# Transformer layer: cross-attention, relative-position self-attention, ternary-weight feed-forward

A Trainium2 kernel in raw Bass, and a series of changes to it. Each change is traced through the code, then its result is given.

The kernel first folds the cross-attention projection weights into combined matrices: TensorE transposes and multiplies them in PSUM, and ScalarE copies the pieces into SBUF. VectorE and GpSimd normalise the rows of `x`, TensorE turns them, and `fold` forms the query side that is scored against context tiles in a pipelined loop over pairs of batches. A later dense phase runs row tile by row tile through self-attention with relative positions and a feed-forward block with ternary weights. Each engine has its own instruction stream, and counted semaphores such as `query_weights_ps`, `query_weights_out`, `yT_out` and `vec_ready` order the accesses to shared SBUF carvings and PSUM banks. `u_ps` and `max_ps` each fill one bank and are reused by many steps.

## The inputs

The reference program's inputs, by name, type and shape:

~~~text
x: float32 [16, 64, 512]
ctx_768: float32 [16, 1601, 384]
L0_xattn_ln1_g: float32 [512]
L0_xattn_ln1_b: float32 [512]
L0_xattn_ln2_g: float32 [384]
L0_xattn_ln2_b: float32 [384]
L0_xattn_Wq: float32 [512, 512]
L0_xattn_bq: float32 [512]
L0_xattn_Wk: float32 [384, 512]
L0_xattn_bk: float32 [512]
L0_xattn_Wv: float32 [384, 512]
L0_xattn_bv: float32 [512]
L0_xattn_Wo: float32 [512, 512]
L0_xattn_bo: float32 [512]
L0_attn_Wq: float32 [512, 512]
L0_attn_bq: float32 [512]
L0_attn_Wk: float32 [512, 512]
L0_attn_bk: float32 [512]
L0_attn_Wv: float32 [512, 512]
L0_attn_bv: float32 [512]
L0_attn_Wo: float32 [512, 512]
L0_attn_bo: float32 [512]
L0_attn_rel_emb: float32 [1023, 32]
L0_ffn_W1: float32 [2048, 512]
L0_ffn_b1: float32 [2048]
L0_ffn_W2: float32 [512, 2048]
L0_ffn_b2: float32 [512]
~~~

## The kernel

This version passes the check below. Parts that the changes do not touch are left out, as marked.

~~~python
from contextlib import ExitStack
import concourse.bass as bass
from concourse import mybir
F32 = mybir.dt.float32
F16 = mybir.dt.float16
BF16 = mybir.dt.bfloat16
ALU = mybir.AluOpType
ACT = mybir.ActivationFunctionType
AX = mybir.AxisListType
P = 128
def build_program(nc, A, out):
    B, L, D = A["x"].shape
    _, S, DC = A["ctx_768"].shape
    E = A["L0_xattn_Wq"].shape[1]
    ROWS = B * L
    NT = ROWS // P
    KD, KC, KE = D // P, DC // P, E // P
    FT = S // P
    TAIL = S - FT * P
    NJ = FT + 1
    NP = B // 2
    CH = 4
    NCH = (NJ + CH - 1) // CH
    NL = (NJ + 1) // 2
    LEAD = 5
    NK = FT * P + TAIL
    SCALE = float(E) ** -0.5
    EPS = 1e-5
    ctx = ExitStack()
    with ctx:
        def sb(name, shape, dt=F32):
            return ctx.enter_context(nc.sbuf_tensor(name, shape, dt))
        def sem(name):
            return ctx.enter_context(nc.semaphore(name))
        bank = [ctx.enter_context(nc.psum_tensor(f"bank{i}", [P, 512], F32)) for i in range(2)]
        s_ps = ctx.enter_context(nc.psum_tensor("s_ps", [P, 2048], F32))
        scores_ps = [s_ps[:, 0:1024], s_ps[:, 1024:2048]]
        u_ps = ctx.enter_context(nc.psum_tensor("u_ps", [P, 512], F32))
        max_ps = ctx.enter_context(nc.psum_tensor("max_ps", [P, 512], F32))
        ones_f = sb("ones_f", [P, P])
        ident_f = sb("ident_f", [P, P])
        ident_h = sb("ident_h", [P, P], F16)
        minus_half = sb("minus_half", [P, 16])
        x_sb = sb("x_sb", [P, NT, D])
        VEC = {}
        rows = 0
        for key, n in (("xattn_ln1_g", KD), ("xattn_ln1_b", KD), ("xattn_bq", KE), ("xattn_bk", KE),
                       ("xattn_ln2_g", KC), ("xattn_ln2_b", KC), ("xattn_bv", KE), ("attn_bq", KD),
                       ("attn_bk", KD), ("ffn_b1", A["L0_ffn_b1"].shape[0] // P)):
            VEC[key] = (rows, n)
            rows += n
        NVEC = rows
        vec = sb("vec", [P, NVEC])
        vec_s = sb("vec_s", [P, NVEC])
        def cols(key, c):
            return vec_s[:, VEC[key][0] + c:VEC[key][0] + c + 1]
        def col(key, c):
            return vec[:, VEC[key][0] + c:VEC[key][0] + c + 1]
        yT_all = sb("yT_all", [P, KD, ROWS])
        cT = yT_all[:, 0:KC, :]
        t_vec = sb("t_vec", [P, KE])
        u_const = sb("u_const", [P, KC])
        c_const = sb("c_const", [P, 1])
        cq = sb("cq", [P, NT])
        sv_vec = sb("sv_vec", [P, KE])
        AREA = 174 * 1024 - 64
        area = sb("area", [P, AREA // 4])
        def carve(at, shape, dt=F32):
# ... lines 69 to 74 left out
            v = v if dt == F32 else v.bitcast(dt)
            if len(shape) > 2:
                letters = "abcde"[:len(shape) - 1]
                v = v.rearrange(f"p ({' '.join(letters)}) -> p {' '.join(letters)}", **{l: n for l, n in zip(letters[1:], shape[2:])})
            return v, at + (size + 3) // 4 * 4
# ... lines 80 to 82 left out
        wqT, at = carve(at, [P, KE, D])
        wkT, at = carve(at, [P, KE, DC + 1])
        wqk, at = carve(at, [P, KD, DC + 1])
        xwo, _ = carve(0, [P, KE, D])
        xwv, _ = carve(KD * E * 4, [P, KC, E])
        wvT, _ = carve((KD + KC) * E * 4, [P, KE, DC])
        DENSE_KEPT = at
        vec_rows, _ = carve(at, [NVEC, P])
        xwvo, at = carve(at, [P, KC, D])
        ln_st, ln_at = carve(at, [P, NT, 6])
# ... lines 93 to 97 left out
        F = A["L0_ffn_b1"].shape[0]
        KF = F // P
        H = D // A["L0_attn_rel_emb"].shape[1]
        DH = D // H
        HC = P // DH
        HP = H // 2
        REL = 2 * L
        MAXP = (A["L0_attn_rel_emb"].shape[0] + 1) // 2
# ... lines 106 to 112 left out
        DENSE_BIG = at
        WPIECE = 4 * F // 4
        wsum_raw, _ = carve(0, [P, 4, WPIECE])
        def pair(shape, dt=F32):
            nonlocal at
            v0, at = carve(at, shape, dt)
            v1, at = carve(at, shape, dt)
            return [v0, v1]
        a_sb, at = carve(at, [P, KC, ROWS])
        raw = pair([P, 2, NJ, DC])
        y, _ = carve(at - 2 * NJ * DC * 4, [P, NT, D])
        xT = pair([P, 2, KC, CH * P])
        yw, _ = carve(at - 2 * KC * CH * P * 4, [P, D])
        pb, at = carve(at, [P, NK])
        NS = 2 * NJ
# ... lines 128 to 140 left out
        NSLOT = ROWS // P
# ... lines 142 to 145 left out
        awo, at = carve(at, [P, KD, D])
        cnat, at = carve(at, [P, DC])
        assert at <= DENSE_KEPT
        at = DENSE_BIG
# ... lines 150 to 181 left out
        def sm(a, n=1):
            return small[:, a:a + n]
        STAT1, MV1, VE1, RS1, STAT2, MV2, VE2, RS2 = 0, 6, 8, 9, 10, 16, 18, 19
        WSUM, WSCALE, WTHR, WNTHR, BMAX, FS, FINV, BEXP = 56, 28, 30, 32, 39, 40, 41, 42
        ksc = sm(48, KD)
        skew = nc.dram_tensor("skew", (P, H * REL), F32, kind="Internal").ap()
# ... lines 188 to 219 left out
        OUT_S = 3 * KE
        OUT_T = OUT_S + KE
        OUT_C = OUT_T + KD + 2
        XVO_TURNED, XVO_ROW = KE, KE + KC + 1
        WO_OUT = KE
        EXTRA = {j: ("fold", j) for j in range(KC)}
        EXTRA |= {KC + i: ("xvo", i) for i in range(XVO_ROW + 1)}
        PT_USES = [(k, q, g) for k in range(NP + 2) for q, g in ((k - 1, 0), (k - 2, NCH), (k - 1, 1), (k - 1, 2), (k - 1, 3))
                   if 0 <= q < NP]
        PT_COUNT = {(q, g): i for i, (k, q, g) in enumerate(PT_USES)}
        FBANK = [wr, ww, wr, ww]
        TURN_AT = [{"k": [0], "relative": [1, 2], "values": [3]},
                   {"scores": [4], "xattn_o": [5], "y_turn": [6], "q": [7], "k": [8], "relative": [9], "att_turn": [10, 11],
                    "values": [12], "att_values": [13], "att_o": [14, 15]}]
        W_BUF = [0, 1, 2, 3, 0, 1, 0, 1]
        W_BEFORE = {4: 0, 5: 1, 6: 4, 7: 5}
        NW = 8
        def w_piece(i):
            if i < NW // 2:
                return A["L0_ffn_W1"].rearrange("(c p) e -> p c e", p=P)[:, 4 * i:4 * i + 4, :]
            return A["L0_ffn_W2"].rearrange("(c p) e -> p c e", p=P)[:, i - 4:i - 3, :]
        def at_least(eng, semaphore, value):
            if not (isinstance(value, int) and value <= 0):
                eng.wait_ge(semaphore, value)
        def stat_at(u, j):
            return 8 * (j // CH) + CH * u + j % CH if j < FT else 2 * FT + u
        POOL_NORMS = 2 * (NJ - NCH + 1)
        def wait_alone(eng, semaphore, value):
            eng.wait_ge(s["ident_ready"], 1)
            eng.wait_ge(semaphore, value)
        out_rows = out.rearrange("b l d -> (b l) d")
        def rows(t):
            return slice(t * P, (t + 1) * P) if isinstance(t, int) else bass.ds(t * P, P)
        def tile(t):
            return x_sb[:, t, :] if isinstance(t, int) else x_sb[:, bass.ds(t, 1), :].squeeze(1)
# ... lines 255 to 265 left out
        def _(sp):
            sp.dma_start(wk[:, :, :], A["L0_xattn_Wk"].rearrange("(c p) e -> p c e", p=P)).then_inc(s["wk_loaded"], 16)
            sp.dma_start(wq[:, :, :], A["L0_xattn_Wq"].rearrange("(c p) e -> p c e", p=P)).then_inc(s["wq_loaded"], 16)
            for key, (r, n) in VEC.items():
                sp.dma_start(vec_rows[r:r + n, :], A["L0_" + key].rearrange("(c p) -> c p", p=P)).then_inc(s["vec_loaded"], 16)
            for t in range(NT):
                sp.dma_start(x_sb[:, t, :], A["x"].rearrange("b l d -> (b l) d")[t * P:(t + 1) * P, :]).then_inc(x_loaded[t // (NT // 2)], 16)
# ... lines 273 to 280 left out
            def load_next(p, k):
                sp.wait_ge(s["tile_weighted"], NJ * (p - 2) + min(2 * k + 2, NJ))
                load_pair(p, k)
            for k in range(NL):
                load_pair(0, k)
            sp.wait_ge(s["query_weights_ps"], 2 * KE + KD + 4)
            sp.dma_start(xwv, A["L0_xattn_Wv"].rearrange("(c p) e -> p c e", p=P)).then_inc(s["xvo_loaded"], 16)
            sp.dma_start(xwo, A["L0_xattn_Wo"].rearrange("(c p) e -> p c e", p=P)).then_inc(s["xvo_loaded"], 16)
# ... lines 289 to 292 left out
            def load_for_sum(i):
                if i >= 4:
                    sp.wait_ge(s["wsum_done"], 2 * (i - 3))
                src = w_piece(i)
                sp.dma_start(wsum_raw[:, i % 4, :].rearrange("p (c e) -> p c e", c=src.shape[1]), src).then_inc(wsum_loaded[i % 4], 16)
# ... lines 298 to 312 left out
            for dst, key in ((awq, "attn_Wq"), (awk, "attn_Wk"), (awv, "attn_Wv"), (awo, "attn_Wo")):
                sp.dma_start(dst, A["L0_" + key].rearrange("(c p) e -> p c e", p=P)).then_inc(s["dense_loaded"], 16)
            sp.wait_ge(s["pt_taken"], len(PT_USES))
            def load_w(i):
                if i in W_BEFORE:
                    sp.wait_ge(s["ternary_done"], W_BEFORE[i] + 1)
                src = w_piece(i)
                sp.dma_start(wraw[W_BUF[i]].rearrange("p (c e) -> p c e", c=src.shape[1]), src).then_inc(wraw_loaded[W_BUF[i]], 16)
# ... lines 321 to 329 left out
            def skew_store(t):
                at_least(sp, s["radd_done"], t)
                sp.wait_ge(s["relative_taken"], HC * (t + 1))
                sp.dma_start(skew, gs.rearrange("p h r -> p (h r)")).then_inc(s["skew_stored"], 16)
            def skew_load(t):
                sp.wait_ge(s["skew_stored"], 16 * (t + 1))
                for v in range(2):
                    src = bass.AP(tensor=skew.tensor, offset=v * L * H * REL + L - 1, ap=[[H * REL - 1, L], [REL, H], [1, L]])
                    sp.dma_start(rsk[v * L:(v + 1) * L, :, :], src).then_inc(s["skew_loaded"], 16)
            def store(t):
                wait_alone(sp, s["out_ready"], t + 1)
                sp.dma_start(out_rows[rows(t), :], ot).then_inc(s["stored"], 16)
# ... lines 342 to 353 left out
        def _(pool):
            pool.memset(ones_f[:, :], 1.0).then_inc(s["consts_ready"], 1)
            pool.memset(minus_half[:, :], -0.5).then_inc(s["consts_ready"], 1)
            pool.wait_ge(s["consts_ready"], 2)
            pool.affine_select(out=ident_f[:, :], in_=ones_f[:, :], compare_op=ALU.is_equal, fill=0.0, base=0,
                               pattern=[[-1, P]], channel_multiplier=1).then_inc(s["ident_ready"], 1)
            for i in range(4):
                sl = slice(NT // 2 * (i % 2), NT // 2 * (i % 2 + 1))
                pool.wait_ge(s["ln_var"], i + 1)
                pool.tensor_tensor(ln_r[:, sl], ln_ve[:, sl], minus_half[:, 0:NT // 2], ALU.pow).then_inc(s["ln_rstd"], 1)
            def rstd(p, g):
                b, n = p % 2, 8 if g < NCH - 1 else 2
                sl = slice(8 * g, 8 * g + n)
                pool.wait_ge(s["var_ready"], NCH * p + g + 1)
                pool.tensor_tensor(rs[b][:, sl], ve[b][:, sl], minus_half[:, 0:n], ALU.pow).then_inc(s["rstd_ready"], 1)
                pool.wait_ge(s["negmu_ready"], NCH * p + g + 1)
                pool.wait_ge(s["rstd_ready"], NCH * p + g + 1)
            def norm(p, j, u):
                b, i, m = p % 2, stat_at(u, j), P if j < FT else TAIL
                pool.tensor_scalar(raw[b][0:m, u, j, :], raw[b][0:m, u, j, :], negmu[b][0:m, i:i + 1], rs[b][0:m, i:i + 1],
                                   ALU.add, ALU.mult).then_inc(s["key_normed"], 1)
            for p in range(NP):
                for g in range(NCH):
                    rstd(p, g)
                    for j in range(CH * g, min(CH * (g + 1), NJ)):
                        if j % CH < CH - 1:
                            for u in range(2):
                                norm(p, j, u)
            def pw(a, b, t, var, done):
                pool.wait_ge(s[var], t + 1)
                pool.tensor_tensor(sm(b), sm(a), minus_half[:, 0:1], ALU.pow).then_inc(s[done], 1)
            pool.wait_ge(s["pt_taken"], len(PT_USES))
            pool.affine_select(out=anti_f[:, :], in_=ones_f[:, :], compare_op=ALU.is_equal, fill=0.0, base=-(P - 1),
                               pattern=[[1, P]], channel_multiplier=1).then_inc(s["anti_ready"], 1)
            pool.wait_ge(s["anti_ready"], 1)
            pool.wait_ge(s["rows_loaded"], 16 * (HC + 3))
            pool.tensor_tensor(xbo, xbo, xvo_bias, ALU.add).then_inc(s["x_biased"], 1)
            pool.wait_ge(s["x_biased"], 1)
            def with_bias(ts):
                for t in ts:
                    pool.tensor_tensor(x_sb[:, t, :], x_sb[:, t, :], xbo, ALU.add).then_inc(s["x_biased"], 1)
            with_bias([0])
            def dense(t, proj, att, ffn):
                if proj:
                    pw(VE1, RS1, t, "ln1_var", "ln1_rstd")
                if isinstance(t, int) and t == 0:
                    with_bias(range(1, NT))
                if att:
                    pw(VE2, RS2, t - 1, "ln2_var", "ln2_rstd")
                    pool.wait_ge(s["att_out_taken"], t)
                    at_least(pool, s["out_ready"], t - 1)
                    pool.tensor_tensor(xb2, zc, fb2, ALU.add).then_inc(s["residual2_ready"], 1)
            run_dense(pool, dense)
        @block.scalar
        def _(act):
            act.wait_ge(s["ident_ready"], 1)
            act.copy(ident_h[:, :], ident_f[:, :]).then_inc(s["ident_ready"], 1)
            act.wait_ge(s["vec_ready"], 2)
            for e in range(KE):
                act.wait_ge(s["query_weights_ps"], e + 1)
                act.copy(wkT[:, e, 0:DC], tb[e][:, 0:DC]).then_inc(s["query_weights_out"], 1)
            for e in range(KE):
                act.wait_ge(s["query_weights_ps"], KE + e + 1)
                act.copy(wqT[:, e, :], tb[e]).then_inc(s["query_weights_out"], 1)
            act.wait_ge(s["query_weights_ps"], 2 * KE + 2)
            for e in range(KE):
                act.activation(wkT[:, e, DC:DC + 1], u_ps[:, e:e + 1], ACT.Identity, bias=col("xattn_bk", e), scale=1.0).then_inc(s["query_weights_out"], 1)
            act.wait_ge(s["query_weights_ps"], 2 * KE + 2)
            for e in range(KE):
                act.activation(t_vec[:, e:e + 1], u_ps[:, KE + e:KE + e + 1], ACT.Identity, bias=col("xattn_bq", e), scale=1.0).then_inc(s["query_weights_out"], 1)
            for c in range(KD):
                act.wait_ge(s["query_weights_ps"], 2 * KE + 3 + c)
                act.activation(wqk[:, c, :], tb[c][:, 0:DC + 1], ACT.Identity, bias=0.0, scale=col("xattn_ln1_g", c)).then_inc(s["query_weights_out"], 1)
            act.wait_ge(s["query_weights_ps"], 2 * KE + KD + 4)
            act.copy(u_const[:, :], u_ps[:, 8:8 + KC]).then_inc(s["query_weights_out"], 1)
            act.copy(c_const[:, :], u_ps[:, 16:17]).then_inc(s["query_weights_out"], 1)
            def rows_out(h):
                for t in range(NT // 2 * h, NT // 2 * (h + 1)):
                    act.wait_ge(s["xT_ready"], t + 1)
                    act.copy(yT_all[:, :, t * P:(t + 1) * P], xb3[t % 3][:, :].rearrange("p (c r) -> p c r", c=KD)).then_inc(s["yT_out"], 1)
            def xvo_out(i, src):
                act.wait_ge(s["xvo_ps"], i + 1)
                if i == 0:
                    for e in range(KE):
                        act.activation(sv_vec[:, e:e + 1], src[:, e:e + 1], ACT.Identity, bias=col("xattn_bv", e), scale=1.0).then_inc(s["xvo_taken"], 1)
                elif i <= XVO_TURNED:
                    act.copy(wvT[:, i - 1, :], src[:, 0:DC]).then_inc(s["xvo_taken"], 1)
                elif i < XVO_ROW:
                    m = i - XVO_TURNED - 1
                    act.activation(xwvo[:, m, :], src[:, :], ACT.Identity, bias=0.0, scale=col("xattn_ln2_g", m)).then_inc(s["xvo_taken"], 1)
                else:
                    act.copy(xvo_bias, src[:, :]).then_inc(s["xvo_taken"], 1)
            rows_out(0)
            rows_out(1)
            def magnitude(i, half):
                if half == 0:
                    act.wait_ge(wsum_loaded[i % 4], 16 * (i // 4 + 1))
                part = wsum_raw[:, i % 4, half * WPIECE // 2:(half + 1) * WPIECE // 2]
                act.activation(part, part, ACT.Abs, bias=0.0, scale=1.0, accum_out=sm(WSUM + 2 * i + half)).then_inc(s["wsum_done"], 1)
            def evacuate(p, j):
                c, m = NCH * p + j // CH, P if j < FT else TAIL
                if c == 1:
                    act.wait_ge(s["cq_sums"], NT)
                at_least(act, s["chunk_scored"], c - 1)
                for u in range(2):
                    act.wait_ge(s["key_turned"], 2 * (NJ * p + j) + u + 1)
                    act.copy(xT[c % 2][:, u, :, (j % CH) * P:(j % CH) * P + m],
                             bank[u][:, 0:KC * P].rearrange("p (c k) -> p c k", c=KC)[:, :, 0:m]).then_inc(s["turned_copied"], 1)
            def exps(q, part):
                sl = slice(0, CH * P) if part == 0 else slice(CH * P, NK)
                act.wait_ge(s["exp_bias_ready"], q + 1)
                act.activation(pb[:, sl], s_ps[:, sl], ACT.Exp, bias=ebias[:, :], scale=1.0,
                               accum_out=zs[:, part:part + 1]).then_inc(s["exp_done"], 1)
            def pt_out(q, g):
                n = min(CH, NJ - CH * g)
                act.wait_ge(s["pt_turned"], PT_COUNT[q, g] + 1)
                before = NJ * q + CH * g - NSLOT + n if g >= 2 else NJ * (q - 1) + (FT if g == 0 else NJ)
                at_least(act, s["tile_weighted"], before)
                o = CH * g % NSLOT
                m = P if n == CH else TAIL
                act.copy(pT[0:m, o:o + n, :], max_ps[0:m, 0:n * P].rearrange("p (s k) -> p s k", k=P)).then_inc(s["pt_taken"], 1)
            def context_out(r):
                act.wait_ge(s["pt_turned"], PT_COUNT[r, NCH] + 1)
                act.copy(cT[:, :, r * P:(r + 1) * P], max_ps[:, 0:KC * P].rearrange("p (c q) -> p c q", c=KC)).then_inc(s["pt_taken"], 1)
            for p in range(NP + 2):
                q, r = p - 1, p - 2
                for j in range(NJ):
                    if p < NP:
                        evacuate(p, j)
                        if p == 0 and j in EXTRA and EXTRA[j][0] == "xvo":
                            xvo_out(EXTRA[j][1], (u_ps, max_ps)[j % 2])
                        if 2 <= p < 6 and j in (3, 5, 8, 11):
                            n = (3, 5, 8, 11).index(j)
# ... lines 487 to 501 left out
            def row_exp(t):
                act.wait_ge(s["rowsub_done"], t + 1)
                act.activation(psb, ssb, ACT.Exp, bias=0.0, scale=1.0).then_inc(s["rowexp_done"], 1)
            def pt_out(t):
                for i in range(2):
                    act.wait_ge(s["probs_turned"], 2 * t + i + 1)
                    at_least(act, s["values_ps"], t)
                    act.copy(ptT[:, 4 * i:4 * i + 4, :].rearrange("p a b -> p (a b)"), gbank[i]).then_inc(s["probs_taken"], 1)
            def yT_out(t):
                act.wait_ge(s["y_turned"], t + 1)
                at_least(act, s["v_ps"], t)
                act.copy(yT.rearrange("p a b -> p (a b)"), ws[:, :]).then_inc(s["yT_taken"], 1)
            def q_out(t):
                act.wait_ge(s["q_ps"], t + 1)
                for m in range(KD):
                    act.activation(q2T[:, m, :], wr[:, m * P:(m + 1) * P], ACT.Identity, bias=col("attn_bq", m), scale=1.0).then_inc(s["q_taken"], 1)
# ... lines 518 to 524 left out
            def g_out(t):
                act.wait_ge(s["relative_ps"], t + 1)
                at_least(act, s["skew_stored"], 16 * t)
                for h in (2, 3, 0, 1):
                    act.copy(gs[:, KD * h:KD * (h + 1), :].rearrange("p a b -> p (a b)"), hbank[h]).then_inc(s["relative_taken"], 1)
            def z_out(t):
                act.wait_ge(s["z_turned"], t + 1)
                at_least(act, s["hidden_ps"], 4 * t)
                act.copy(zh.rearrange("p a b -> p (a b)"), ww[:, :]).then_inc(s["z_high_ready"], 1)
            def turned_out(t, place):
                if not isinstance(t, int) or t > 1:
                    return
                for g in TURN_AT[t].get(place, []):
                    act.wait_ge(s["turned_w_ps"], g + 1)
                    i, half = g // 2, g % 2
                    src = u_ps[:, :].bitcast(F16)
                    if i < NW // 2:
                        act.copy(w1T[:, 2 * half:2 * half + 2, 4 * i * P:4 * (i + 1) * P], src.rearrange("p (o f) -> p o f", o=2)).then_inc(s["turned_w_taken"], 1)
                    else:
                        act.copy(w2T[:, 8 * half:8 * half + 8, (i - 4) * P:(i - 3) * P], src.rearrange("p (f o) -> p f o", f=8)).then_inc(s["turned_w_taken"], 1)
            def dense(t, proj, att, ffn):
                turned_out(t, "scores")
# ... lines 547 to 551 left out
                    yT_out(t)
                turned_out(t, "y_turn")
                if ffn:
                    gelus(t - 2, [3])
                if att:
                    row_exp(t - 1)
                if proj:
                    q_out(t)
                    turned_out(t, "q")
                    k_out(t)
                    turned_out(t, "k")
                    g_out(t)
                turned_out(t, "relative")
                if att:
                    pt_out(t - 1)
                for place in ("att_turn", "values", "att_values", "att_o"):
                    turned_out(t, place)
            run_dense(act, dense)
        @block.tensor
        def _(pe):
            pe.wait_ge(s["ident_ready"], 2)
            pe.wait_ge(s["vec_loaded"], 16 * len(VEC))
            pe.transpose(max_ps[:, 0:NVEC], vec_rows[:, :], ident_f[0:NVEC, 0:NVEC]).then_inc(s["vec_turned"], 1)
            pe.wait_ge(s["wk_loaded"], 16)
            for e in range(KE):
                for c in range(KC):
                    ins = pe.transpose(tb[e][:, c * P:(c + 1) * P], wk[:, c, e * P:(e + 1) * P], ident_f[:, :])
                ins.then_inc(s["query_weights_ps"], 1)
            pe.wait_ge(s["wq_loaded"], 16)
            for e in range(KE):
                pe.wait_ge(s["query_weights_out"], e + 1)
                for c in range(KD):
                    ins = pe.transpose(tb[e][:, c * P:(c + 1) * P], wq[:, c, e * P:(e + 1) * P], ident_f[:, :])
                ins.then_inc(s["query_weights_ps"], 1)
            pe.wait_ge(s["vec_ready"], 2)
            for n, (w, vec_key, kk) in enumerate(((wk, "xattn_ln2_b", KC), (wq, "xattn_ln1_b", KD))):
                for e in range(KE):
                    for c in range(kk):
                        ins = pe.matmul(u_ps[:, KE * n + e:KE * n + e + 1], w[:, c, e * P:(e + 1) * P], col(vec_key, c),
                                        start=(c == 0), stop=(c == kk - 1))
                ins.then_inc(s["query_weights_ps"], 1)
            pe.wait_ge(s["query_weights_out"], OUT_S)
            for c in range(KD):
                for e in range(KE):
                    ins = pe.matmul(tb[c][:, 0:DC + 1], wqT[:, e, c * P:(c + 1) * P], wkT[:, e, :], start=(e == 0), stop=(e == KE - 1))
                ins.then_inc(s["query_weights_ps"], 1)
            pe.wait_ge(s["query_weights_out"], OUT_T)
            for m in range(KC):
                for e in range(KE):
                    ins = pe.matmul(u_ps[:, 8 + m:9 + m], wkT[:, e, m * P:(m + 1) * P], t_vec[:, e:e + 1], start=(e == 0), stop=(e == KE - 1))
            ins.then_inc(s["query_weights_ps"], 1)
            for e in range(KE):
                ins = pe.matmul(u_ps[:, 16:17], t_vec[:, e:e + 1].to_broadcast([P, P]), wkT[:, e, DC:DC + 1], start=(e == 0), stop=(e == KE - 1))
            ins.then_inc(s["query_weights_ps"], 1)
            def turn_rows(h):
                for t in range(NT // 2 * h, NT // 2 * (h + 1)):
                    pe.wait_ge(s["ln_done"], NT + t + 1)
                    at_least(pe, s["yT_out"], t - 2)
                    for c in range(KD):
                        ins = pe.transpose(xb3[t % 3][:, c * P:(c + 1) * P], y[:, t, c * P:(c + 1) * P], ident_f[:, :])
                    ins.then_inc(s["xT_ready"], 1)
            def const_row():
                pe.wait_ge(s["query_weights_out"], OUT_T + KD)
                for c in range(KD):
                    ins = pe.matmul(tb[3][:, c * P:(c + 1) * P], wqk[:, c, DC:DC + 1].to_broadcast([P, P]), ident_f[:, :], start=True, stop=True)
                ins.then_inc(s["crow_ps"], 1)
            def fold(h, m, dst):
                if m == 0:
                    pe.wait_ge(s["yT_out"], NT // 2 * (h + 1))
                    pe.wait_ge(s["query_weights_out"], OUT_C)
                for c in range(KD):
                    ins = pe.matmul(dst[:, :], wqk[:, c, m * P:(m + 1) * P], yT_all[:, c, h * 512:(h + 1) * 512], start=(c == 0), stop=(c == KD - 1))
                ins.then_inc(s["folded_ps"], 1)
            def xvo(i, dst):
                if i == 0:
                    pe.wait_ge(s["xvo_loaded"], 32)
                    for e in range(KE):
                        for c in range(KC):
                            ins = pe.matmul(dst[:, e:e + 1], xwv[:, c, e * P:(e + 1) * P], col("xattn_ln2_b", c), start=(c == 0), stop=(c == KC - 1))
                elif i <= XVO_TURNED:
                    for c in range(KC):
                        ins = pe.transpose(dst[:, c * P:(c + 1) * P], xwv[:, c, (i - 1) * P:i * P], ident_f[:, :])
                elif i < XVO_ROW:
                    m = i - XVO_TURNED - 1
                    pe.wait_ge(s["xvo_taken"], WO_OUT + XVO_TURNED)
                    for e in range(KE):
                        ins = pe.matmul(dst[:, :], wvT[:, e, m * P:(m + 1) * P], xwo[:, e, :], start=(e == 0), stop=(e == KE - 1))
                else:
                    for e in range(KE):
                        ins = pe.matmul(dst[:, :], sv_vec[:, e:e + 1].to_broadcast([P, P]), xwo[:, e, :], start=(e == 0), stop=(e == KE - 1))
                ins.then_inc(s["xvo_ps"], 1)
            def extra(j):
                kind, i = EXTRA[j]
                dst = (u_ps, max_ps)[j % 2]
                if kind == "fold":
                    if i >= 2:
                        pe.wait_ge(s["a_ready"], KC + i - 1)
                    fold(1, i, dst)
                else:
                    if i < 2:
                        pe.wait_ge(s["a_ready"], KC + i + 2)
                    else:
                        pe.wait_ge(s["xvo_taken"], WO_OUT + i - 2)
                    xvo(i, dst)
            const_row()
            turn_rows(0)
            for m in range(KC):
                fold(0, m, tb[m])
            turn_rows(1)
            def turn(p, j):
                b, m = p % 2, P if j < FT else TAIL
                if j % CH < CH - 1:
                    pe.wait_ge(s["key_normed"], POOL_NORMS * p + 2 * (j - j // CH) + 2)
                else:
                    pe.wait_ge(s["key_normed_v"], 2 * (NCH - 1) * p + 2 * (j // CH) + 2)
                if p == 0 and j == 0:
                    pe.wait_ge(s["yT_out"], NT)
                for u in range(2):
                    at_least(pe, s["turned_copied"], 2 * (NJ * p + j) + u - 1)
                    for c in range(KC):
                        ins = pe.transpose(bank[u][:, c * P:c * P + m], raw[b][0:m, u, j, c * P:(c + 1) * P], ident_f[0:m, 0:m])
                    ins.then_inc(s["key_turned"], 1)
            def scores(p, ch):
                x = xT[(NCH * p + ch) % 2]
                n = min(CH, NJ - CH * ch) * P if ch < NCH - 1 else TAIL
                if ch == 0 and p in (0, NP // 2):
                    pe.wait_ge(s["a_ready"], KC * (1 + p // (NP // 2)))
                if p == 0 and ch == NCH - 1:
                    pe.wait_ge(s["cq_sums"], NT)
                at_least(pe, s["exp_done"], 2 * p - 1 if ch == 0 else 2 * p)
                pe.wait_ge(s["turned_copied"], 2 * (NJ * p + min(CH * (ch + 1), NJ)))
# ... lines 683 to 687 left out
            def turn_probs(q, g):
# ... lines 689 to 694 left out
                for i in range(n):
                    ins = pe.transpose(max_ps[0:m, i * P:(i + 1) * P], pb[:, (CH * g + i) * P:(CH * g + i) * P + m], ident_f[:, :])
                ins.then_inc(s["pt_turned"], 1)
            def weighted(q, j):
# ... lines 699 to 703 left out
                for u in range(2):
                    ins = pe.matmul(u_ps[u * L:(u + 1) * L, 0:DC], pT[0:m, j % NSLOT, u * L:(u + 1) * L], raw[b][0:m, u, j, :],
                                    start=(j == 0), stop=(j == NJ - 1))
                ins.then_inc(s["tile_weighted"], 1)
            def turn_context(r):
                pe.wait_ge(s["pt_taken"], PT_COUNT[r, NCH])
                pe.wait_ge(s["context_scaled"], r + 1)
                for c in range(KC):
                    ins = pe.transpose(max_ps[:, c * P:(c + 1) * P], cnat[:, c * P:(c + 1) * P], ident_f[:, :])
                ins.then_inc(s["pt_turned"], 1)
            for p in range(NP + 2):
                q, r = p - 1, p - 2
                for j in range(NJ):
# ... lines 717 to 739 left out
                    if p < NP and j == NJ - 1:
                        scores(p, 2)
                        scores(p, 3)
            pe.wait_ge(s["pt_taken"], len(PT_USES))
            pe.wait_ge(s["dense_loaded"], 16 * 4)
            def small_sums():
# ... lines 746 to 750 left out
                pe.wait_ge(s["b1_step"], 1)
                pe.transpose(gbank[0][0:1, 0:P], sm(BMAX), ident_f[:, :]).then_inc(s["small_ps"], 1)
                pe.wait_ge(s["b1_step"], 2)
                pe.matmul(gbank[1][:, 0:2], ones_f[0:1, :], small[0:1, 44:46], start=True, stop=True).then_inc(s["small_ps"], 1)
            def turn_w(t, place):
                if not isinstance(t, int) or t > 1:
                    return
                for g in TURN_AT[t].get(place, []):
# ... lines 759 to 761 left out
                    for b in range(8):
                        at = (b % 4) * D + (2 * half + b // 4) * P if i < NW // 2 else (8 * half + b) * P
                        ins = pe.transpose(u_ps[:, b * P // 2:(b + 1) * P // 2].bitcast(F16), wter[i % 3][:, at:at + P], ident_h[:, :])
                    ins.then_inc(s["turned_w_ps"], 1)
            def xattn_o(t):
                pe.wait_ge(s["context_tile_ready"], t + 1)
                at_least(pe, s["att_out_taken"], t - 1)
                for c in range(KC):
                    ins = pe.matmul(ws[:, :], c2T[:, c, :], xwvo[:, c, :], start=(c == 0), stop=(c == KC - 1))
                ins.then_inc(s["xattn_ps"], 1)
# ... lines 772 to 801 left out
            def y_turn(t):
                pe.wait_ge(s["y_ready"], t + 1)
                for c in range(KD):
                    ins = pe.transpose(ws[:, c * P:(c + 1) * P], yn[:, c * P:(c + 1) * P], ident_f[:, :])
                ins.then_inc(s["y_turned"], 1)
# ... lines 807 to 835 left out
            def att_o(t):
                pe.wait_ge(s["values_taken"], t + 1)
                for c in range(KD):
                    ins = pe.matmul(ws[:, :], ctxT[:, c, :], awo[:, c, :], start=(c == 0), stop=(c == KD - 1))
                ins.then_inc(s["att_out_ps"], 1)
# ... lines 841 to 858 left out
            def z_turn(t):
                pe.wait_ge(s["z_ready"], t + 1)
                for c in range(KD):
                    ins = pe.transpose(ww[:, c * P:(c + 1) * P], zn[:, c * P:(c + 1) * P], ident_f[:, :])
                ins.then_inc(s["z_turned"], 1)
# ... lines 864 to 919 left out
        def _(dve):
            def stats(w):
# ... lines 922 to 933 left out
                if j % CH == CH - 1 or j == NJ - 1:
# ... lines 935 to 938 left out
                    dve.tensor_scalar(negmu[b][:, sl], mv[b][:, sl, 0], -1.0, None, ALU.mult).then_inc(s["negmu_ready"], 1)
            dve.wait_ge(s["vec_turned"], 1)
            dve.tensor_copy(vec[:, :], max_ps[:, 0:NVEC]).then_inc(s["vec_ready"], 1)
            dve.tensor_scalar(vec_s[:, :], max_ps[:, 0:NVEC], SCALE, None, ALU.mult).then_inc(s["vec_ready"], 1)
            for u in range(2):
                dve.memset(mv[u][:, :, :], 1.0).then_inc(s["padding_set"], 1)
# ... lines 945 to 958 left out
            def row_norm(i, h):
                src = (x_sb, y)[i]
                dve.wait_ge(s["ln_rstd"], 2 * i + h + 1)
                for t in range(NT // 2 * h, NT // 2 * (h + 1)):
                    dve.tensor_scalar(y[:, t, :], src[:, t, :], ln_mv[:, t, 0:1], ln_r[:, t:t + 1], ALU.subtract,
                                      ALU.mult).then_inc(s["ln_done"], 1)
# ... lines 965 to 974 left out
            def weights(h, c, src):
                dve.wait_ge(s["folded_ps"], KC * h + c + 1)
                dve.tensor_scalar(a_sb[:, c, h * 512:(h + 1) * 512], src[:, :], u_const[:, c:c + 1], cols("xattn_ln2_g", c), ALU.add,
                                  ALU.mult).then_inc(s["a_ready"], 1)
            def query_constants():
                dve.wait_ge(s["crow_ps"], 1)
                dve.wait_ge(s["ln_done"], 2 * NT)
                for t in range(NT):
                    at_least(dve, s["cq_sums"], t)
                    dve.tensor_tensor_reduce(yw, y[:, t, :], tb[3][:, :], 1.0, 0.0, ALU.mult, ALU.add, cq[:, t:t + 1]).then_inc(s["cq_sums"], 1)
                dve.wait_ge(s["cq_sums"], NT)
                dve.wait_ge(s["query_weights_out"], OUT_C)
                dve.tensor_scalar(cq[:, :], cq[:, :], c_const[:, :], SCALE, ALU.add, ALU.mult).then_inc(s["cq_ready"], 1)
            query_constants()
            for c in range(KC):
# ... lines 990 to 998 left out
            def chunk_max(p, ch):
                n = min(CH, NJ - CH * ch) * P if ch < NCH - 1 else TAIL
                dve.wait_ge(s["chunk_scored"], NCH * p + ch + 1)
                dve.tensor_reduce(mx[:, ch:ch + 1], s_ps[:, ch * CH * P:ch * CH * P + n], AX.X, ALU.max).then_inc(s["chunk_max"], 1)
# ... lines 1003 to 1010 left out
            def reciprocal(q):
                dve.wait_ge(s["exp_done"], 2 * (q + 1))
                dve.tensor_tensor(zt[:, :], zs[:, 0:1], zs[:, 1:2], ALU.add).then_inc(s["sums_added"], 1)
                dve.wait_ge(s["sums_added"], q + 1)
                dve.reciprocal(rz[:, q % 2:q % 2 + 1], zt[:, :]).then_inc(s["reciprocal_ready"], 1)
            def context(r):
                dve.wait_ge(s["tile_weighted"], NJ * (r + 1))
                dve.wait_ge(s["reciprocal_ready"], r + 1)
                at_least(dve, s["pt_turned"], PT_COUNT[r - 1, NCH] + 1 if r >= 1 else 0)
                dve.tensor_scalar(cnat, u_ps[:, 0:DC], rz[:, r % 2:r % 2 + 1], None, ALU.mult).then_inc(s["context_scaled"], 1)
            for p in range(NP + 2):
                q, r = p - 1, p - 2
# ... lines 1023 to 1041 left out
            def link(ins):
                chain[0] += 1
                ins.then_inc(s["small_step"], 1)
                dve.wait_ge(s["small_step"], chain[0])
            def small_values():
# ... lines 1047 to 1049 left out
                dve.wait_ge(s["b1_max_step"], 2)
                dve.tensor_scalar(ksc[:, :], vec[:, VEC["attn_bk"][0]:VEC["attn_bk"][0] + KD], DH ** -0.5, None, ALU.mult).then_inc(s["b1_step"], 1)
                for w in range(2):
                    link(dve.tensor_reduce(sm(WSCALE + w), ww[:, NW * w:NW * (w + 1)], AX.X, ALU.add))
# ... lines 1054 to 1058 left out
                INT = mybir.dt.int32
# ... lines 1060 to 1064 left out
            def ternary(i):
# ... lines 1066 to 1071 left out
                dve.scalar_tensor_tensor(out=wter[i % 3], in0=wraw[W_BUF[i]], scalar=sm(WTHR + i // 4), in1=wneg, op0=ALU.is_gt,
                                         op1=ALU.subtract).then_inc(s["ternary_done"], 1)
            dve.wait_ge(s["pt_taken"], len(PT_USES))
            dve.tensor_reduce(sm(BMAX), vec[:, VEC["ffn_b1"][0]:VEC["ffn_b1"][0] + KF], AX.X, ALU.max, apply_absolute_value=True).then_inc(s["b1_step"], 1)
            def context_tile(t):
                at_least(dve, s["xattn_ps"], t)
                src = cT[:, :, t * P:(t + 1) * P] if isinstance(t, int) else cT[:, :, bass.ds(t * P, P)]
                dve.tensor_copy(c2T, src).then_inc(s["context_tile_ready"], 1)
# ... lines 1080 to 1088 left out
            def softmax_a(t):
# ... lines 1090 to 1097 left out
                dve.wait_ge(s["rowmax_done"], t + 1)
                dve.tensor_tensor(ssb, ssb, rows16[:, 0, :].unsqueeze(2).to_broadcast([P, H, L]), ALU.subtract).then_inc(s["rowsub_done"], 1)
            def softmax_b(t):
                dve.wait_ge(s["rowexp_done"], t + 1)
                dve.tensor_reduce(rows16[:, 1, :], psb, AX.X, ALU.add).then_inc(s["rowsum_done"], 1)
                dve.wait_ge(s["rowsum_done"], t + 1)
                def lk(ins, i):
                    ins.then_inc(s["row_scale_step"], 1)
                    dve.wait_ge(s["row_scale_step"], 5 * t + i)
# ... lines 1107 to 1110 left out
                lk(dve.tensor_tensor(rows16[:, 4, :], rows16[:, 4, :], rows16[:, 2, :], ALU.mult), 5)
                dve.tensor_tensor(psb, psb, rows16[:, 4, :].unsqueeze(2).to_broadcast([P, H, L]), ALU.mult).then_inc(s["probs_ready"], 1)
            def x1(t):
                dve.wait_ge(s["x_biased"], t + 2)
# ... lines 1115 to 1135 left out
            def ctx_out(t):
                dve.wait_ge(s["values_ps"], t + 1)
                dve.tensor_copy(ctxT.rearrange("p (c o) r -> p o c r", o=2),
                                s_ps[:, 0:1024].rearrange("p (o x) -> p o x", o=2)[:, :, 0:2 * P].rearrange("p o (c r) -> p o c r", r=P)).then_inc(s["values_taken"], 1)
            def v_out(t):
                dve.wait_ge(s["v_ps"], t + 1)
                dve.tensor_tensor(v2, wr[:, :].rearrange("p (v x) -> p v x", v=2), abv[:, 0:D // 2].unsqueeze(1).to_broadcast([P, 2, D // 2]),
                                  ALU.add).then_inc(s["v_taken"], 1)
            def z_low(t):
                dve.wait_ge(s["z_high_ready"], t + 1)
                dve.tensor_tensor(zl.rearrange("p a b -> p (a b)"), ww[:, :], zh.rearrange("p a b -> p (a b)"), ALU.subtract).then_inc(s["z_low_ready"], 1)
            def result(t):
                dve.wait_ge(s["ffn_out_ps"], t + 1)
                dve.wait_ge(s["residual2_ready"], t + 1)
                at_least(dve, s["stored"], 16 * t)
                dve.scalar_tensor_tensor(out=ot, in0=u_ps[:, :], scalar=sm(FINV), in1=xb2, op0=ALU.mult, op1=ALU.add).then_inc(s["out_ready"], 1)
            def dense(t, proj, att, ffn):
                first = t if isinstance(t, int) and t < 2 else None
# ... lines 1154 to 1191 left out
def kernel(**inputs):
# ... lines 1193 to 1198 left out
    for name, a in inputs.items():
        a = _np.ascontiguousarray(a)
        arrays[f"in_{name}_dram"] = a
        args[name] = nc.dram_tensor(f"in_{name}_dram", a.shape, _mybir.dt.from_np(a.dtype), kind="ExternalInput").ap()
    out = nc.dram_tensor("out_dram", inputs["x"].shape, _mybir.dt.float32, kind="ExternalOutput").ap()
# ... lines 1204 to 1206 left out
~~~

## The check

Each version is built for the chip and then run in the instruction-level simulator with its race detector on. The run must end, and the outputs must be finite and agree with the reference within bounds. A version can fail by a data race (a PSUM bank conflict among them), a semaphore race, a deadlock, NaN or inf, wrong values, a read of memory that it has not written, or a refusal by the build. The simulator fills memory that was never written with NaN and refuses most reads of bytes that still belong to an earlier tile.

## Change 1, to the kernel above

~~~diff
--- before.py
+++ after.py
@@ -444,6 +444,9 @@
                 else:
                     act.copy(xvo_bias, src[:, :]).then_inc(s["xvo_taken"], 1)
             rows_out(0)
+            act.wait_ge(s["query_weights_ps"], 2 * KE + KD + 4)
+            act.copy(u_const[:, :], u_ps[:, 8:8 + KC]).then_inc(s["query_weights_out"], 1)
+            act.copy(c_const[:, :], u_ps[:, 16:17]).then_inc(s["query_weights_out"], 1)
             rows_out(1)
             def magnitude(i, half):
                 if half == 0:
~~~

The change adds, between `rows_out(0)` and `rows_out(1)` on ScalarE, a second copy of `u_ps` columns into `u_const` and `c_const`, and leaves the earlier pair in place. Two things are to be checked: whether the VectorE reads of `u_const` and `c_const` are ordered against both pairs of writes, and whether `u_ps` columns 8 to 16 still hold the constants when the second pair reads them.

With `KE` = `KD` = 4, the earlier ScalarE code raises `query_weights_out` by 4 + 4 + 4 + 4 + 4 + 2 = 22, so `OUT_C` = 22 marks the first write of `c_const`. The new pair follows the four copies of `rows_out(0)` and adds counts 23 and 24. VectorE's `query_constants` awaits `crow_ps`, its own `ln_done` and `OUT_C`; `const_row`, which raises `crow_ps`, awaits `OUT_T + KD` = 20. All of these can hold before count 24, so the read of `c_const[:, :]` races with the second write. `weights` has the same hole at `u_const`, but `query_constants()` is called right after its definition, ahead of any call of `weights`, and is met first.

The new wait asks for 16 of `query_weights_ps`, raised by the last matmul into column 16. `fold(1, i, dst)` in `extra` awaits `yT_out` of 8 before it writes `u_ps`, and those counts stand behind the pair in ScalarE's FIFO queue. The source holds. Both pairs store equal values, but the check forbids the race itself.

Verdict: it fails with a data race.

Result: the version failed with a data race.

~~~text
RaceCondition: Single-core race (core 0)
READ(c_const) without proper synchronization with prior op WRITE(c_const) which is Activation instruction #29, but this READ is only synchronized with Activation instructions through #23.
Prior Instruction I-768 : ACT TensorCopy out=[dt.float32@c_const_set:[[1, 128], [1, 1]]] in=[dt.float32@u_ps_set+16:[[512, 128], [1, 1]]]  update:S[query_weights_out]++1
Current Instruction I-6842 : DVE TensorScalarPtr wait:S[query_weights_out]>=22 out=[dt.float32@cq_set:[[8, 128], [1, 8]]] in=[dt.float32@cq_set:[[8, 128], [1, 8]], dt.float32@c_const_set:[[1, 128], [1, 1]], 0.04419417382415922] op0=AluOpType.add reverse0=False op1=AluOpType.mult reverse1=False apply_transpose=False is_tensor_scalar_addr=False is_scalar_tensor_tensor=False is_tensor_tensor_scan=False negate_second_output=False  update:S[cq_ready]++1
~~~

## Change 2, to the kernel above

This one passes the check and is taken as given; a later change starts from it.

~~~diff
--- before.py
+++ after.py
@@ -610,6 +610,15 @@
                     for c in range(KD):
                         ins = pe.transpose(xb3[t % 3][:, c * P:(c + 1) * P], y[:, t, c * P:(c + 1) * P], ident_f[:, :])
                     ins.then_inc(s["xT_ready"], 1)
+            def query_constants():
+                pe.wait_ge(s["query_weights_out"], OUT_T)
+                for m in range(KC):
+                    for e in range(KE):
+                        ins = pe.matmul(u_ps[:, 8 + m:9 + m], wkT[:, e, m * P:(m + 1) * P], t_vec[:, e:e + 1], start=(e == 0), stop=(e == KE - 1))
+                ins.then_inc(s["query_weights_ps"], 1)
+                for e in range(KE):
+                    ins = pe.matmul(u_ps[:, 16:17], t_vec[:, e:e + 1].to_broadcast([P, P]), wkT[:, e, DC:DC + 1], start=(e == 0), stop=(e == KE - 1))
+                ins.then_inc(s["query_weights_ps"], 1)
             def const_row():
                 pe.wait_ge(s["query_weights_out"], OUT_T + KD)
                 for c in range(KD):
@@ -653,11 +662,13 @@
                     else:
                         pe.wait_ge(s["xvo_taken"], WO_OUT + i - 2)
                     xvo(i, dst)
+            turn_rows(0)
+            query_constants()
             const_row()
-            turn_rows(0)
-            for m in range(KC):
-                fold(0, m, tb[m])
+            fold(0, 0, tb[0])
+            fold(0, 1, tb[1])
             turn_rows(1)
+            fold(0, 2, tb[2])
             def turn(p, j):
                 b, m = p % 2, P if j < FT else TAIL
                 if j % CH < CH - 1:
~~~

## Change 3, on top of change 2

~~~diff
--- before.py
+++ after.py
@@ -24,6 +24,7 @@
     NL = (NJ + 1) // 2
     LEAD = 5
     NK = FT * P + TAIL
+    WARM = 20
     SCALE = float(E) ** -0.5
     EPS = 1e-5
     ctx = ExitStack()
@@ -408,13 +409,13 @@
         def _(act):
             act.wait_ge(s["ident_ready"], 1)
             act.copy(ident_h[:, :], ident_f[:, :]).then_inc(s["ident_ready"], 1)
-            act.wait_ge(s["vec_ready"], 2)
             for e in range(KE):
                 act.wait_ge(s["query_weights_ps"], e + 1)
                 act.copy(wkT[:, e, 0:DC], tb[e][:, 0:DC]).then_inc(s["query_weights_out"], 1)
             for e in range(KE):
                 act.wait_ge(s["query_weights_ps"], KE + e + 1)
                 act.copy(wqT[:, e, :], tb[e]).then_inc(s["query_weights_out"], 1)
+            act.wait_ge(s["vec_ready"], 2)
             act.wait_ge(s["query_weights_ps"], 2 * KE + 2)
             for e in range(KE):
                 act.activation(wkT[:, e, DC:DC + 1], u_ps[:, e:e + 1], ACT.Identity, bias=col("xattn_bk", e), scale=1.0).then_inc(s["query_weights_out"], 1)
@@ -424,9 +425,6 @@
             for c in range(KD):
                 act.wait_ge(s["query_weights_ps"], 2 * KE + 3 + c)
                 act.activation(wqk[:, c, :], tb[c][:, 0:DC + 1], ACT.Identity, bias=0.0, scale=col("xattn_ln1_g", c)).then_inc(s["query_weights_out"], 1)
-            act.wait_ge(s["query_weights_ps"], 2 * KE + KD + 4)
-            act.copy(u_const[:, :], u_ps[:, 8:8 + KC]).then_inc(s["query_weights_out"], 1)
-            act.copy(c_const[:, :], u_ps[:, 16:17]).then_inc(s["query_weights_out"], 1)
             def rows_out(h):
                 for t in range(NT // 2 * h, NT // 2 * (h + 1)):
                     act.wait_ge(s["xT_ready"], t + 1)
@@ -444,6 +442,9 @@
                 else:
                     act.copy(xvo_bias, src[:, :]).then_inc(s["xvo_taken"], 1)
             rows_out(0)
+            act.wait_ge(s["query_weights_ps"], 2 * KE + KD + 4)
+            act.copy(u_const[:, :], u_ps[:, 8:8 + KC]).then_inc(s["query_weights_out"], 1)
+            act.copy(c_const[:, :], u_ps[:, 16:17]).then_inc(s["query_weights_out"], 1)
             rows_out(1)
             def magnitude(i, half):
                 if half == 0:
@@ -570,8 +571,8 @@
         @block.tensor
         def _(pe):
             pe.wait_ge(s["ident_ready"], 2)
-            pe.wait_ge(s["vec_loaded"], 16 * len(VEC))
-            pe.transpose(max_ps[:, 0:NVEC], vec_rows[:, :], ident_f[0:NVEC, 0:NVEC]).then_inc(s["vec_turned"], 1)
+            for i in range(WARM):
+                pe.transpose(u_ps[:, i % 4 * P:(i % 4 + 1) * P], ident_f[:, :], ident_f[:, :])
             pe.wait_ge(s["wk_loaded"], 16)
             for e in range(KE):
                 for c in range(KC):
@@ -583,6 +584,8 @@
                 for c in range(KD):
                     ins = pe.transpose(tb[e][:, c * P:(c + 1) * P], wq[:, c, e * P:(e + 1) * P], ident_f[:, :])
                 ins.then_inc(s["query_weights_ps"], 1)
+            pe.wait_ge(s["vec_loaded"], 16 * len(VEC))
+            pe.transpose(max_ps[:, 0:NVEC], vec_rows[:, :], ident_f[0:NVEC, 0:NVEC]).then_inc(s["vec_turned"], 1)
             pe.wait_ge(s["vec_ready"], 2)
             for n, (w, vec_key, kk) in enumerate(((wk, "xattn_ln2_b", KC), (wq, "xattn_ln1_b", KD))):
                 for e in range(KE):
@@ -595,14 +598,6 @@
                 for e in range(KE):
                     ins = pe.matmul(tb[c][:, 0:DC + 1], wqT[:, e, c * P:(c + 1) * P], wkT[:, e, :], start=(e == 0), stop=(e == KE - 1))
                 ins.then_inc(s["query_weights_ps"], 1)
-            pe.wait_ge(s["query_weights_out"], OUT_T)
-            for m in range(KC):
-                for e in range(KE):
-                    ins = pe.matmul(u_ps[:, 8 + m:9 + m], wkT[:, e, m * P:(m + 1) * P], t_vec[:, e:e + 1], start=(e == 0), stop=(e == KE - 1))
-            ins.then_inc(s["query_weights_ps"], 1)
-            for e in range(KE):
-                ins = pe.matmul(u_ps[:, 16:17], t_vec[:, e:e + 1].to_broadcast([P, P]), wkT[:, e, DC:DC + 1], start=(e == 0), stop=(e == KE - 1))
-            ins.then_inc(s["query_weights_ps"], 1)
             def turn_rows(h):
                 for t in range(NT // 2 * h, NT // 2 * (h + 1)):
                     pe.wait_ge(s["ln_done"], NT + t + 1)
~~~

The change adds warm-up transposes, delays the vector transpose, moves the `u_const` and `c_const` copies behind `rows_out(0)`, and leaves `query_constants` as the only computation of those constants. Two things are to be checked: whether TensorE and ScalarE can each reach the increments the other awaits through `turn_rows(0)` and `fold`, and whether the warm-up writes to `u_ps` are ordered against its later uses.

On ScalarE, the `vec_ready` wait now follows the copies into `wkT` and `wqT`, so `query_weights_out` reaches 4 for the `wq` transposes and the delayed vector transpose is reached. `rows_out(0)` awaits only `xT_ready` 1 to 4. `turn_rows(0)` needs `ln_done` up to 12, from norms that VectorE issues ahead of its own `query_constants`, and `yT_out` 1 at t = 3, raised by the first copy of `rows_out(0)`. TensorE then enters `query_constants` with `OUT_T` = 16 met and raises `query_weights_ps` from 4 + 4 + 2 + 4 = 14 to 16. The moved copies await exactly 16, hence the only computation, and raise `query_weights_out` to 22. `const_row()` needs 20, met by the `wqk` activations, and `fold(0, 0, tb[0])` needs 22 and `yT_out` 4. Each wait is served by an earlier step.

The 20 warm-up transposes write `u_ps` on TensorE after `ident_ready` 2. The next writes are TensorE's bias matmuls; the Trainium skill, "TensorE: Matmul & The Clock Gate", states that matmuls start and complete in program order. Each column opens with `start=(c == 0)`, which overwrites. ScalarE's first read of `u_ps` awaits `query_weights_ps` 10, behind all of them.

Verdict: it passes the check.

Result: the version passed the check.

## Change 4, to the kernel above

~~~diff
--- before.py
+++ after.py
@@ -408,7 +408,6 @@
         def _(act):
             act.wait_ge(s["ident_ready"], 1)
             act.copy(ident_h[:, :], ident_f[:, :]).then_inc(s["ident_ready"], 1)
-            act.wait_ge(s["vec_ready"], 2)
             for e in range(KE):
                 act.wait_ge(s["query_weights_ps"], e + 1)
                 act.copy(wkT[:, e, 0:DC], tb[e][:, 0:DC]).then_inc(s["query_weights_out"], 1)
~~~

The change removes ScalarE's wait on `vec_ready` ahead of the copies into `wkT` and `wqT`. Two things are to be checked: whether every ScalarE read of `vec` through `col` is still ordered after VectorE's write by another semaphore chain, and whether no access to `max_ps` or `tb` by another engine relied on ScalarE's copies starting after `vec_ready`.

VectorE writes `vec` and `vec_s` and raises `vec_ready` to 2. ScalarE's first reads through `col` are the `wkT[:, e, DC:DC + 1]` activations with `col("xattn_bk", e)`, behind `act.wait_ge(s["query_weights_ps"], 2 * KE + 2)`, a wait for 10 with `KE` = 4. The `wk` and `wq` transposes supply 8 of those counts. Counts 9 and 10 come from TensorE's matmuls into `u_ps`, which stand behind `pe.wait_ge(s["vec_ready"], 2)`. Count 10 therefore implies both VectorE writes, and the later reads of `col` follow in ScalarE's stream.

The freed copies read `tb[e]` and touch neither `vec` nor `max_ps`. Each waits for its own transpose, `e + 1` or `KE + e + 1` of `query_weights_ps`. TensorE rewrites `tb[e]` for `wq` only after `query_weights_out` reaches `e + 1`, and for `wqk` only after `OUT_S` = 12, so every overwrite follows the read it replaces. `max_ps` keeps its own chain: the transpose raises `vec_turned`, VectorE reads behind it, and TensorE awaits `vec_ready` before the bias matmuls. Neither order used the removed wait.

Verdict: it passes the check.

Result: the version passed the check.

## Change 5, to the kernel above

~~~diff
--- before.py
+++ after.py
@@ -583,6 +583,8 @@
                 for c in range(KD):
                     ins = pe.transpose(tb[e][:, c * P:(c + 1) * P], wq[:, c, e * P:(e + 1) * P], ident_f[:, :])
                 ins.then_inc(s["query_weights_ps"], 1)
+            pe.wait_ge(s["vec_loaded"], 16 * len(VEC))
+            pe.transpose(max_ps[:, 0:NVEC], vec_rows[:, :], ident_f[0:NVEC, 0:NVEC]).then_inc(s["vec_turned"], 1)
             pe.wait_ge(s["vec_ready"], 2)
             for n, (w, vec_key, kk) in enumerate(((wk, "xattn_ln2_b", KC), (wq, "xattn_ln1_b", KD))):
                 for e in range(KE):
~~~

The change repeats the transpose of `vec_rows` into `max_ps`, with its `vec_turned` increment, after the `wq` transposes and keeps the first one. Two things are to be checked: whether VectorE's two reads of `max_ps` are ordered before the repeated write, and whether `vec_rows` still holds the loaded vectors and `max_ps` has no other live contents at that point.

VectorE reads `max_ps` twice, into `vec` and `vec_s`, and each read raises `vec_ready`. ScalarE awaits `vec_ready` at 2 ahead of its first copy into `wkT`, and those copies raise `query_weights_out` to 4 with `KE` = 4. TensorE's `wq` transposes await `e + 1`, so 4 at e = 3, and the repeated transpose stands behind them. The chain runs from both reads through `vec_ready` and `query_weights_out` to the repeated write.

`vec_rows` and `xwvo` are carved at the same `at`. `xwvo` is written in `xvo_out`, called after `rows_out(1)`, which awaits `xT_ready` counts that TensorE raises after the repeat. The vectors are still in place, and `vec_loaded` already stands at its full count. TensorE's stream is printed from its start to this line, and its only earlier write to `max_ps` is the first transpose, whose values VectorE now holds in SBUF.

`vec_turned` rises to 2, while `dve.wait_ge(s["vec_turned"], 1)` asks for 1, so that wait still opens on the first transpose. `vec_ready` keeps its two increments.

Verdict: it passes the check.

Result: the version passed the check.

## Change 6, on top of change 3

~~~diff
--- before.py
+++ after.py
@@ -571,8 +571,8 @@
         @block.tensor
         def _(pe):
             pe.wait_ge(s["ident_ready"], 2)
-            for i in range(WARM):
-                pe.transpose(u_ps[:, i % 4 * P:(i % 4 + 1) * P], ident_f[:, :], ident_f[:, :])
+            pe.wait_ge(s["vec_loaded"], 16 * len(VEC))
+            pe.transpose(max_ps[:, 0:NVEC], vec_rows[:, :], ident_f[0:NVEC, 0:NVEC]).then_inc(s["vec_turned"], 1)
             pe.wait_ge(s["wk_loaded"], 16)
             for e in range(KE):
                 for c in range(KC):
~~~

The change replaces the warm-up transposes with a transpose of `vec_rows` into `max_ps` at the start of TensorE's stream, keeping the later identical one. Two things are to be checked: whether every wait on `vec_turned` and `vec_ready` keeps its meaning with two increments of `vec_turned`, and whether a semaphore chain orders VectorE's reads of `max_ps` before the later transpose writes it.

The opening transpose raises `vec_turned` to 1 and the later one to 2. VectorE waits with `dve.wait_ge(s["vec_turned"], 1)`, so its two reads of `max_ps` follow the first transpose. `vec_ready` still gets one increment per read, and the waits for 2 on TensorE and ScalarE still mean that both reads are done. The counts keep their meaning.

In the version it starts from, ScalarE's `vec_ready` wait stands behind the copies into `wkT` and `wqT`. Those copies await only `query_weights_ps`, and they raise the `query_weights_out` counts 1 to 4 that TensorE's `wq` transposes need. Up to the later transpose TensorE awaits `ident_ready`, `vec_loaded`, `wk_loaded`, `wq_loaded` and `query_weights_out`, none of which follows VectorE; its own `vec_ready` wait comes one line after the write.

TensorE can therefore write `max_ps` while VectorE is still reading it for `vec_s`. Equal values do not excuse this: the Trainium skill, "PSUM — Partial Sum Buffer", says two engines on one bank and quadrant at once raise a collision error and corrupt reads.

Verdict: it fails with a data race.

Result: the version failed with a data race.

~~~text
PsumBankConflict: PSUM bank conflict (core 0): PE WRITE(max_ps) and the earlier DVE READ(max_ps) both use PSUM bank 7, partitions 0-31, and nothing orders them: the earlier instruction is DVE instruction #2 and engine PE is only synchronized with DVE instructions through #0. Two engines may not access one 2048-byte PSUM bank within the same 32-partition quadrant at the same time, reads included and whether or not their bytes overlap (here partitions 0-127 on DVE and 0-127 on PE): the bank is one single-ported RAM per partition and the hardware does not arbitrate. On trn2 the NEFF runs to completion and NRT reports TRAINIUM_NC_ERROR_TYPE_PSUM_COLLISION (NRT_EXEC_COMPLETED_WITH_ERR, code 1004), a colliding read can return corrupted data and a colliding Activation or DVE write is mostly dropped; measured for every pairing of a PE write, an Activation read or write and a DVE read or write in one block, clean across quadrants and across banks. Order the two with a semaphore wait, or put them on different banks. (neuron-cc's scheduler fences such pairs, in a pass concourse does not run; Tile serializes the accesses to each PSUM bank.)
[cut]
~~~
